# Gated RNN-LSTM stack with mixture-of-experts and conditioned low-rank adapter

A Trainium2 kernel in raw Bass, and a series of changes to it. Each change is traced through the code, then its result is given.

The kernel runs sixteen blocks of sixteen time steps: the tensor engine multiplies for the LSTM of block `it`, the RNN of block `it + 1` and the shared expert of block `it - 1`. The LSTM and expert weights arrive by DMA in `stage[0]` and `stage[1]` and are split, piece by piece, into fp16 high and low parts: the scalar engine writes the high part and counts `a_whi`, the vector engine writes the low part and counts `v_wlo`. Later phases route each sample through two chosen experts and then through a low-rank adapter built per sample. Every engine has its own instruction stream, and named semaphores with explicit counts order the reuse of SBUF slices and of the eight PSUM banks between engines.

## The inputs

The reference program's inputs, by name, type and shape:

~~~text
x: float32 [16, 256, 256]
cond_1024: float32 [16, 256]
L0_cond_Wx: float32 [256, 256]
L0_cond_Wh: float32 [256, 256]
L0_cond_b: float32 [256]
L1_cond_Wx: float32 [256, 1024]
L1_cond_Wh: float32 [256, 1024]
L1_cond_b: float32 [1024]
L2_cond_gate_w: float32 [768, 4]
L2_cond_gate_b: float32 [4]
L2_cond_time_w: float32 [256, 8]
L2_cond_time_b: float32 [8]
L2_cond_ew1: float32 [4, 256, 1024]
L2_cond_eb1: float32 [4, 1024]
L2_cond_ew2: float32 [4, 1024, 256]
L2_cond_eb2: float32 [4, 256]
L2_cond_sw1: float32 [256, 1024]
L2_cond_sb1: float32 [1024]
L2_cond_sw2: float32 [1024, 256]
L2_cond_sb2: float32 [256]
L3_cond_base_up: float32 [256, 256]
L3_cond_base_down: float32 [256, 256]
L3_cond_ln_gamma: float32 [256]
L3_cond_ln_beta: float32 [256]
L3_cond_W1: float32 [256, 256]
L3_cond_bias1: float32 [256]
L3_cond_W2: float32 [256, 8192]
L3_cond_bias2: float32 [8192]
~~~

## The kernel

This version passes the check below. Parts that the changes do not touch are left out, as marked.

~~~python
from contextlib import ExitStack
import concourse.bass as bass
import numpy as np
from concourse import mybir
F32 = mybir.dt.float32
F16 = mybir.dt.float16
I32 = mybir.dt.int32
ALU = mybir.AluOpType
ACT = mybir.ActivationFunctionType
AX_X = mybir.AxisListType.X
P = 128
B, T, D = 16, 256, 256
C = D // P
U = 16
NB = T // U
G = 8
H = 4
E = 4
SHARED = E
F = 1024
M = F // P
R = 8
K3 = 3 * R
Q = 4
HI, LO = 0, 1
S_RNN = 64.0
S_LSTM = 64.0
S_W1 = 256.0
S_W2 = 256.0
S_AD = 64.0
S_LOW = 8.0
HEAD, WRIST = T // 3, 2 * (T // 3)
SEGMENTS = [(0, HEAD), (HEAD, WRIST), (WRIST, T)]
FIG_TILES = [2, 3, 0, 1, 6, 7]
O_TILES = [4, 5]
def build_program(nc, a, out, scratch):
    ctx = ExitStack()
    with ctx:
        def sb(name, shape, dt):
            return ctx.enter_context(nc.sbuf_tensor(name, shape, dt))
        def sem(name):
            return ctx.enter_context(nc.semaphore(name))
        X = sb("X", [P, C, B, T], F32)
        XHL = sb("XHL", [P, 2, C, B, T], F16)
        WE = sb("WE", [P, 2 * (E + 1), 2, C * F], F16)
# ... lines 46 to 48 left out
        LW = seq[:, 0:8192].rearrange("p (h w c n) -> p h w c n", h=2, w=2, c=C)
        RW = seq[:, 8192:10240].rearrange("p (h w c n) -> p h w c n", h=2, w=2, c=C)
# ... lines 51 to 62 left out
        XR = seq[:, 10240:11264].rearrange("p (h c t b) -> p h c t b", h=2, c=C, t=U)
        XS = seq[:, 11264:12288].rearrange("p (g h c t b) -> p g h c t b", g=2, h=2, c=C, t=G)
        RH = sb("RH", [P, 2, 2, C, B], F16)
        rf = sb("rf", [P, 2, C, B], F32)
        x1s = sb("x1s", [P, 2, C, B], F32)
        LH = sb("LH", [P, 2, 2, C, B], F16)
# ... lines 69 to 76 left out
        GH = sb("GH", [P, 4, 2, 256], F16)
# ... lines 78 to 110 left out
        bank = [ctx.enter_context(nc.psum_tensor(f"bank{i}", [P, 512], F32)) for i in range(8)]
        FIG, OB = bank[0:2], bank[2:4]
        RB, HB, YB = bank[4], bank[5:7], bank[7]
# ... lines 114 to 126 left out
        oh, oh_s = late(2, E, B), late(2, E, B)
        wmask = late(E, 3, B)
        wprod = late(2, E, 3, B)
        wslot = late(2, 3, B)
        tmp_bm, b1sel = late(2, B, M), late(2, B, M)
        tmp_y = late(C, 3 * B)
        ybias = late(C, 3, B)
        idx_f = late(2, B)
        xhl_flat = XHL[:].rearrange("p h c b t -> p (h c b t)")
        xin = xhl_flat.bitcast(F32).rearrange("p (s b d) -> p s b d", s=2, b=B)
        w2_in = stage[1].rearrange("p (c n) -> p c n", c=C)
        dead = stage[0]
        down, up, upT = [dead[:, i * C * D:(i + 1) * C * D].rearrange("p (c n) -> p c n", c=C) for i in range(3)]
        low = [stage[1][0:K3, 512 * i:512 * (i + 1)].bitcast(F16) for i in range(4)]
        adead = WE[:].rearrange("p j h n -> p (j h n)")
        X3 = seq[:, 2 * place[0]:2 * place[0] + 4096].rearrange("p (s h c t) -> p s h c t", s=4, h=2, c=C)
        MH = adead[:, 6144:8192].rearrange("p (s h c t) -> p s h c t", s=2, h=2, c=C)
        fdead = adead[:, 8192:16384].bitcast(F32)
        weff_f = fdead[:, 0:2048].rearrange("p (s q c n) -> p s q c n", s=2, q=2, c=C)
        beside = 2 * place[0] + 4096
        assert beside + 3072 <= 12288
        weff_home = {(0, 0): seq[:, beside:beside + 1024], (1, 0): seq[:, beside + 1024:beside + 2048],
                     (0, 1): seq[:, beside + 2048:beside + 3072], (1, 1): adead[:, 0:1024]}
        weff = {at: home.rearrange("p (h c n) -> p h c n", h=2, c=C) for at, home in weff_home.items()}
        early_f = dead[:, 3 * C * D:4 * C * D].rearrange("p (c n) -> p c n", c=C)
        EARLY = ((0, 0), (0, 1), (1, 0))
        EARLY_PAIR = B // 2 - 2
        mid = fdead[:, 2048:3072].rearrange("p (s c t) -> p s c t", s=2, c=C)
        y4 = fdead[:, 3072:4096].rearrange("p (s k d) -> p s k d", s=2, k=2)
        names = """ld_stage0 ld_stage1 ld_small ld_first ld_cond ld_bias ld_rnn
            ld_x0 ld_x1 ld_x2 ld_x3 ld_x4 ld_x5 ld_x6 ld_x7
            ld_updown ld_low0 ld_low1 ld_low2 ld_low3 st_scratch st_out0 st_out1
            a_whi v_wlo g_const v_const pe_x a_x v_x
            pe_cond v_cond a_cond v_gate pe_gate a_gate v_xr v_x2p v_sum
            a_xr p_xr pe_rx pe_r a_rh  p_rlo p_x1 p_x1h p_x1l
            ld_gate_bias p_gate_bias a_fig_seed a_o_seed pe_fig pe_o a_fig v_ig v_c2 a_tc v_hh v_h2 v_hl v_x2
            pe_h a_g v_gh v_gl pe_d v_y
            pe_mod v_seg v_oh v_wm v_idx v_ln a_ln v_own p_b1 p_bias pe_w2 v_low a_low v_lowlo ld_bias2
            pe_ad v_ad v_x3 pe_e0 pe_e1 v_e0 v_e1 a_e0 a_e1 v_w0 v_w1 a_x3 p_x3
            pe_id pe_mid a_mid v_mid pe_out a_out""".split()
        s = {n: sem(n) for n in names}
        block = ctx.enter_context(nc.Block())
        PIECE = 256
        N_RNN, N_LSTM, N_MATRIX = 1, 16, 8
        LSTM_SPLIT = N_RNN + N_LSTM
        SHARED_SPLIT = LSTM_SPLIT + 2 * N_MATRIX
        ALL_SPLIT = SHARED_SPLIT + 2 * E * N_MATRIX
        def rnn_piece():
            flat = lambda t: t.rearrange("p w c n -> p (w c n)")
            return flat(rnn_raw), S_RNN, flat(RW[:, HI]), flat(RW[:, LO])
# ... lines 177 to 181 left out
        def shared_piece(i):
            w, at = i // N_MATRIX, slice(i % N_MATRIX * PIECE, (i % N_MATRIX + 1) * PIECE)
            j = 2 * SHARED + w
            return stage[w][:, at], (S_W1, S_W2)[w], WE[:, j, HI, at], WE[:, j, LO, at]
        def expert_piece(j, i):
            at = slice(i * PIECE, (i + 1) * PIECE)
            part_ = lambda h: WE[:, bass.ds(j, 1), h, at].rearrange("p o n -> p (o n)")
            return stage[0][:, at], S_W1, part_(HI), part_(LO)
        EXPERT_WINDOWS = (2, 4, 5, 6, 7, 9, 11, 12)
        def x_tiles(half, i):
            return X[:, i % C, 4 * (i // C):4 * (i // C) + 4, half * P:(half + 1) * P]
        def in_slot(b, slot):
            return b * 8 + (16 - 8 * slot)
        def in_quarter(b, r):
            return b * 4 + (16 - 4 * r)
        cols = lambda name, k: a[name].rearrange("(m p) -> p m", p=P)
        def small_tables(engine):
# ... lines 199 to 207 left out
            for dst, src in small:
                engine.dma_start(dst, src).then_inc(s["ld_small"], 16)
        def adapter_steps(engine, step):
            first, turns = 3, 2
# ... lines 212 to 219 left out
        def _(sp):
            with nc.allow_non_contiguous_dma(reason="small tables, once"):
                sp.dma_start(cond[:, :], a["cond_1024"]).then_inc(s["ld_cond"], 16)
                wide = lambda w: w.rearrange("(c p) n -> p c n", p=P)
                def load_x(half, quarter):
# ... lines 225 to 229 left out
                for w, name in enumerate(("L0_cond_Wx", "L0_cond_Wh")):
                    sp.dma_start(rnn_raw[:, w], wide(a[name])).then_inc(s["ld_rnn"], 16)
                sp.wait_ge(s["g_const"], 3)
                for row in (0, 32):
                    sp.dma_start(bias_rows[row:row + 1, 0:4 * D],
                                 a["L1_cond_b"].rearrange("(a n) -> a n", a=1)).then_inc(s["ld_bias"], 16)
                    sp.dma_start(bias_rows[row:row + 1, 4 * D:5 * D],
                                 a["L0_cond_b"].rearrange("(a n) -> a n", a=1)).then_inc(s["ld_bias"], 16)
                for w, name in enumerate(("L1_cond_Wx", "L1_cond_Wh")):
                    sp.dma_start(stage[w][:, :].rearrange("p (c n) -> p c n", c=C), wide(a[name])
                                 ).then_inc(s[f"ld_stage{w}"], 16)
                for quarter in range(4):
                    load_x(1, quarter)
                for i, tile in enumerate(FIG_TILES + O_TILES):
                    sp.dma_start(gate_bias[:, i:i + 1], a["L1_cond_b"][tile * P:(tile + 1) * P].rearrange("(p o) -> p o", o=1)
                                 ).then_inc(s["ld_gate_bias"], 16)
                small_tables(sp)
                sp.wait_ge(s["v_wlo"], N_RNN + N_LSTM // 2)
                sp.dma_start(stage[0][:, :].rearrange("p (c n) -> p c n", c=C), wide(a["L2_cond_sw1"])
                             ).then_inc(s["ld_stage0"], 16)
                sp.wait_ge(s["v_wlo"], LSTM_SPLIT)
                sp.dma_start(stage[1][:, :].rearrange("p (m n) -> p m n", m=M), wide(a["L2_cond_sw2"])
                             ).then_inc(s["ld_stage1"], 16)
                for j in range(2 * E):
                    def load_expert():
                        sp.wait_ge(s["v_wlo"], SHARED_SPLIT + j * N_MATRIX if j else LSTM_SPLIT + N_MATRIX)
                        src = a[("L2_cond_ew1", "L2_cond_ew2")[j % 2]][j // 2]
                        sp.dma_start(stage[0][:, :].rearrange("p (c n) -> p c n", c=(C, M)[j % 2]), wide(src)
                                     ).then_inc(s["ld_stage0"], 16)
                    if j == 0:
                        load_expert()
                        sp.wait_ge(s["v_wlo"], SHARED_SPLIT)
                    else:
                        sp.wait_ge(s["pe_w2"], j)
                        sp.wait_ge(s["v_low"], j)
                    for t in range(4):
                        at = j * 1024 + t * LOW_N
                        sp.dma_start(low_bias[32 * t:32 * t + 32, :],
                                     a["L3_cond_bias2"][at:at + LOW_N].partition_broadcast(2 * B)
                                     ).then_inc(s["ld_bias2"], 16)
                    sp.dma_start(w2_in, wide(a["L3_cond_W2"])[:, :, j * 1024:(j + 1) * 1024]
                                 ).then_inc(s["ld_stage1"], 16)
                    if j > 0:
                        load_expert()
                sp.wait_ge(s["v_wlo"], ALL_SPLIT)
                for dst, name in ((down, "L3_cond_base_down"), (up, "L3_cond_base_up")):
                    sp.dma_start(dst, wide(a[name])).then_inc(s["ld_updown"], 16)
                sp.wait_ge(s["a_low"], Q * C)
                sp.wait_ge(s["v_lowlo"], Q * C)
                for g in range(Q * C):
                    for place, h in enumerate((HI, LO, HI) if g // C in LEFT else (HI, HI, LO)):
                        for t in range(4):
                            at = g % C * P + t * LOW_D
                            dst = scratch[place, :, g // C, at:at + LOW_D].rearrange("(b r) d -> b r d", r=R)
                            sp.dma_start(dst, rows[32 * t:32 * t + B, h, g]).then_inc(s["st_scratch"], 16)
                sp.wait_ge(s["st_scratch"], N_SCRATCH)
            def load_low(b, r):
                sp.dma_start(low[r], scratch[:, bass.ds(b * R, R), :, :].rearrange("h r q d -> h r (q d)")
                             ).then_inc(s[f"ld_low{r}"], 16)
            def store_out(b, slot):
                sp.wait_ge(s["a_out"], b * 2 + 2)
                sp.dma_start(out[bass.ds(b, 1), :, :].rearrange("o (k p) d -> p (o k) d", p=P),
                             y4[:, slot]).then_inc(s[f"st_out{slot}"], 16)
            def step(b, r, prev, this, next1, next2):
                if not isinstance(b, int) or b + 4 < B:
                    sp.wait_ge(s["pe_e1"], b + 1)
                    load_low(b + 4, r)
# ... lines 297 to 304 left out
        def _(pool):
# ... lines 306 to 347 left out
            TT = nc.gpsimd.tensor_tensor
            steps = 0
            for e in range(E):
                hot = oh[:, :, e].rearrange("p k (b o) -> p k b o", o=1).to_broadcast([P, 2, B, M])
                row = eb1[:, e].rearrange("p (k b m) -> p k b m", k=1, b=1).to_broadcast([P, 2, B, M])
                TT(tmp_bm if e else b1sel, hot, row, ALU.mult).then_inc(s["p_b1"], 1)
                steps += 1
                pool.wait_ge(s["p_b1"], steps)
# ... lines 356 to 362 left out
            for e in range(E):
                w = wmask[:, e].rearrange("p (o s) b -> p o (s b)", o=1).to_broadcast([P, C, 3 * B])
                row = eb2[:, e].rearrange("p (c o) -> p c o", o=1).to_broadcast([P, C, 3 * B])
                TT(tmp_y if e else flat, w, row, ALU.mult).then_inc(s["p_bias"], 1)
                steps += 1
                pool.wait_ge(s["p_bias"], steps)
# ... lines 369 to 378 left out
            def step(b, r, prev, this, next1, next2):
                if next2:
                    x3_lo(b + 2, (r + 2) % 4)
            def x3_lo(b, slot):
                pool.wait_ge(s["a_x3"], b + 1)
                x = X[:, :, bass.ds(b, 1), :].rearrange("p c o t -> p c (o t)")
                TT(X3[:, slot, LO], x, X3[:, slot, HI], ALU.subtract).then_inc(s["p_x3"], 1)
# ... lines 386 to 389 left out
        def _(act):
            act.sem_inc(s["a_g"], M)
            with nc.allow_non_contiguous_dma(reason="small tables, once"):
                for dst, src in ((gamma[:, :], a["L3_cond_ln_gamma"].partition_broadcast(B)),
                                 (beta[:, :], a["L3_cond_ln_beta"].partition_broadcast(B)),
                                 (bias1[:, :], cols("L3_cond_bias1", C)),
                                 (AW1[:, :, :], a["L3_cond_W1"].rearrange("(c p) n -> p c n", p=P))):
                    act.dma_start(dst, src).then_inc(s["ld_first"], 16)
            act.wait_ge(s["v_ln"], 1)
            nc.scalar.activation(st[:, 1:2], st[:, 3:4], ACT.Sqrt).then_inc(s["a_ln"], 1)
            def weight_hi(piece):
                view, scale, hi, _lo = piece
                nc.scalar.activation(hi, view, ACT.Copy, scale=scale).then_inc(s["a_whi"], 1)
            def x_first_half(i):
                act.wait_ge(s["pe_x"], i + 1)
                nc.scalar.activation(x_tiles(0, i), bank[i % 4][:, :].rearrange("p (b t) -> p b t", b=4), ACT.Copy
                                     ).then_inc(s["a_x"], 1)
# ... lines 407 to 409 left out
            nc.scalar.activation(XR[:, HI, 0], X[:, 0, :, 0:U].rearrange("p b t -> p t b"), ACT.Copy
                                 ).then_inc(s["a_xr"], 1)
            act.wait_ge(s["ld_rnn"], 32)
            weight_hi(rnn_piece())
            for m in range(C):
                if m == 0:
                    act.wait_ge(s["pe_cond"], 3)
                    act.wait_ge(s["ld_first"], 16 * N_FIRST)
                hid = bank[4][:, 64 + m * B:64 + (m + 1) * B].rearrange("p (o b) -> p o b", o=1).to_broadcast([P, 2, B])
                nc.scalar.activation(hidT[:, m], hid, ACT.Gelu,
# ... lines 420 to 442 left out
            def lstm_cell(blk, u):
                n = blk * U + u
                act.wait_ge(s["v_c2"], n + 1)
                nc.scalar.activation(tc[:], c2[:], ACT.Tanh, scale=0.5).then_inc(s["a_tc"], 1)
# ... lines 447 to 458 left out
            def x_hi(blk, c):
                act.wait_ge(s["pe_rx"], blk)
                nc.scalar.activation(XR[:, HI, c], X[:, c, :, blk * U:(blk + 1) * U].rearrange("p b t -> p t b"),
                                     ACT.Copy).then_inc(s["a_xr"], 1)
# ... lines 463 to 485 left out
            def block_steps(it, first, last, matrix=False):
                for u in range(U):
                    lstm_gates(it, u)
                    if not last:
                        rnn_step(it + 1, u)
                    lstm_cell(it, u)
                    seeds(it, u, last)
                    if not first:
                        for kind, m in FILL[u]:
                            if kind == "h":
                                shared_gelu(it * M + m, m)
                    if it < NB - 2 and u in X_HI:
                        x_hi(it + 2, X_HI.index(u))
                    for i in SHARED_PIECES[u] if first else ():
                        if i % N_MATRIX == 0:
                            act.wait_ge(s[f"ld_stage{i // N_MATRIX}"], 32)
                        if i == 0:
                            act.wait_ge(s["v_const"], 6)
                        weight_hi(shared_piece(i))
                    if matrix and u == HI_WINDOW:
                        low_hi(it - 1)
                    if matrix and u in EXPERT_WINDOWS:
                        i = EXPERT_WINDOWS.index(u)
                        if i == 0:
                            act.wait_ge(s["ld_stage0"], it * 16 + 32)
                        weight_hi(expert_piece(it - 1, i))
            def low_hi(g):
                act.wait_ge(s["v_low"], g + 1)
                nc.scalar.activation(rows[:, HI, bass.ds(g, 1)].rearrange("p o r d -> p d (o r)"),
                                     low_f[:].rearrange("p (d r) -> p d r", r=R), ACT.Copy, scale=S_LOW
                                     ).then_inc(s["a_low"], 1)
            block_steps(0, True, False)
            for it in range(1, 2 * E + 1):
                block_steps(it, False, False, matrix=True)
            for it in range(2 * E + 1, NB - 1):
                block_steps(it, False, False)
            block_steps(NB - 1, False, True)
            for m in range(M):
                shared_gelu(NB * M + m, m)
                if m == 1:
# ... lines 526 to 529 left out
            def x3_hi(b, slot):
                if not isinstance(b, int) or b >= 4:
                    act.wait_ge(s["pe_id"], b - 3)
                nc.scalar.activation(X3[:, slot, HI], X[:, :, bass.ds(b, 1), :].rearrange("p c o t -> p c (o t)"),
                                     ACT.Copy).then_inc(s["a_x3"], 1)
            def weff_hi(n, b, slot, first):
# ... lines 536 to 538 left out
                src = early_f if (n, b) in EARLY else weff_f[:, slot, n]
                nc.scalar.activation(weff[slot, n][:, HI], src, ACT.Copy).then_inc(s[f"a_e{n}"], 1)
            def routed_pair(i):
                for n in range(4 * M):
# ... lines 543 to 550 left out
            for i in range(B // 2 - 1):
                routed_pair(i)
            act.wait_ge(s["v_x3"], 6 + 6 * 2)
            for b in range(2):
                x3_hi(b, b)
# ... lines 556 to 581 left out
        def _(dve):
# ... lines 583 to 586 left out
            def free(ins):
                own[0] += 1
                ins.then_inc(s["v_own"], 1)
            def link(ins):
                free(ins)
                dve.wait_ge(s["v_own"], own[0])
            V = nc.vector
            def weight_lo(n, piece):
                view, scale, hi, lo = piece
                dve.wait_ge(s["a_whi"], n + 1)
                V.scalar_tensor_tensor(lo, view, scale, hi, ALU.mult, ALU.subtract).then_inc(s["v_wlo"], 1)
            def x_out(half, i):
                dve.wait_ge(s["pe_x"], half * 8 + i + 1)
                V.tensor_copy(x_tiles(half, i), x_bank[half][i % 4][:, :].rearrange("p (b t) -> p b t", b=4)
                              ).then_inc(s["v_x"], 1)
# ... lines 602 to 604 left out
            V.memset(c2[:], 0.0).then_inc(s["v_const"], 1)
            dve.wait_ge(s["ld_cond"], 16)
            link(V.reduce_sum(st[:, 0:1], cond[:, :], AX_X))
            link(V.tensor_scalar(st[:, 1:2], st[:, 0:1], 1.0 / D, None, ALU.mult))
# ... lines 609 to 625 left out
            x_out(0, 3)
            dve.wait_ge(s["ld_first"], 16 * N_FIRST)
            link(V.scalar_tensor_tensor(ln[:, :], ln[:, :], st[:, 0:1], gamma[:, :], ALU.mult, ALU.mult))
            V.tensor_tensor(ln[:, :], ln[:, :], beta[:, :], ALU.add).then_inc(s["v_ln"], 1)
# ... lines 630 to 632 left out
            V.tensor_copy(lnT[:].rearrange("p c b -> p (c b)"), bank[4][:, C * B:2 * C * B]).then_inc(s["v_cond"], 1)
            dve.wait_ge(s["ld_bias"], 64)
            dve.wait_ge(s["v_const"], 4)
            def bias_parts(lo, hi_, scale):
# ... lines 637 to 642 left out
            def x_lo(blk, c):
                dve.wait_ge(s["a_xr"], 2 * blk + c)
                V.tensor_tensor(XR[:, LO, c], X[:, c, :, blk * U:(blk + 1) * U].rearrange("p b t -> p t b"),
                                XR[:, HI, c], ALU.subtract).then_inc(s["v_xr"], 1)
            def split_x2(blk, piece):
                at = bass.ds(blk * U, U)
                if piece == 0:
                    dve.wait_ge(s["v_x2"], blk * U + U)
                    V.tensor_copy(xhl[:, HI, :, at], xcb[:, :, at]).then_inc(s["v_x2p"], 1)
                elif piece == 1:
                    dve.wait_ge(s["v_x2p"], blk * 2 + 1)
                    V.tensor_tensor(xhl[:, LO, :, at], xcb[:, :, at], xhl[:, HI, :, at], ALU.subtract
                                    ).then_inc(s["v_x2p"], 1)
                else:
                    half = slice((piece - 2) * B, (piece - 1) * B)
                    V.reduce_sum(blocksum[:, half, bass.ds(blk, 1)], xcb[:, half, at], AX_X).then_inc(s["v_sum"], 1)
            def split_last(part_):
                lo, hi_, at = ((0, 12, 0), (12, U, 2))[part_]
                t = slice((NB - 1) * U + lo, (NB - 1) * U + hi_)
                dve.wait_ge(s["v_x2"], (NB - 1) * U + hi_)
                V.tensor_copy(xhl[:, HI, :, t], xcb[:, :, t]).then_inc(s["v_x2p"], 1)
                dve.wait_ge(s["v_x2p"], (NB - 1) * 2 + at + 1)
                V.tensor_tensor(xhl[:, LO, :, t], xcb[:, :, t], xhl[:, HI, :, t], ALU.subtract
                                ).then_inc(s["v_x2p"], 1)
            def add_y(blk):
                dve.wait_ge(s["pe_d"], blk * M + 2 * M)
                at = bass.ds(blk * U, U)
                V.scalar_tensor_tensor(xcb[:, :, at], YB[:, :].rearrange("p (a t) -> p a t", t=U), 1 / S_W2,
                                       xcb[:, :, at], ALU.mult, ALU.add).then_inc(s["v_y"], 1)
            def shared_lo(tile, m):
                dve.wait_ge(s["a_g"], tile + 1)
                V.tensor_tensor(GH[:, m % 4, LO], gel[:, m % 2], GH[:, m % 4, HI], ALU.subtract
                                ).then_inc(s["v_gl"], 1)
# ... lines 676 to 733 left out
            def seg_sums():
                dve.wait_ge(s["v_sum"], 2 * (NB - 1))
                for seg, (lo, hi_) in enumerate(((0, cut[0]), (cut[0] + 1, cut[1]), (cut[1] + 1, NB - 1))):
                    free(V.reduce_sum(segsum[:, seg, :], blocksum[:, :, lo:hi_], AX_X))
# ... lines 738 to 742 left out
            def means():
                tail = segsum[:, 2:3, :].to_broadcast([P, 2, C * B])
                link(V.tensor_tensor(gate_in[:, 1:3], segsum[:, 0:2], tail, ALU.add))
                link(V.tensor_tensor(gate_in[:, 0], gate_in[:, 1], segsum[:, 1], ALU.add))
# ... lines 747 to 751 left out
            def silu_cond():
                dve.wait_ge(s["a_cond"], 3)
                link(V.scalar_tensor_tensor(silu[:], tcond[:], 1.0, cond2[:], ALU.add, ALU.mult))
                V.tensor_scalar(silu[:], silu[:], 0.25, None, ALU.mult).then_inc(s["v_seg"], 1)
# ... lines 756 to 770 left out
            def add_bias(g):
                dve.wait_ge(s["pe_w2"], g + 1)
                dve.wait_ge(s["ld_bias2"], g * 64 + 64)
                V.tensor_tensor(low_f[:], low_bank, low_bias[:], ALU.add).then_inc(s["v_low"], 1)
            def low_lo(g):
                dve.wait_ge(s["a_low"], g + 1)
# ... lines 777 to 779 left out
            def block_steps(it, first, last, xr, matrix=False):
                for u in range(U):
                    lstm_step(it, u)
                    if last and u in extras:
                        extras[u]()
                    if not first:
                        for k in range(4):
                            if u == (0 if last else SPLIT_WINDOWS[k]):
                                split_x2(it - 1, k)
                        for kind, m in FILL[u]:
                            if kind == "h":
                                shared_lo(it * M + m, m)
                    for i in SHARED_PIECES[u] if first else ():
                        weight_lo(LSTM_SPLIT + i, shared_piece(i))
                    if matrix and u == ADD_WINDOW:
                        add_bias(it - 1)
                    if matrix and u == LO_WINDOW:
                        low_lo(it - 1)
                    if matrix and u in EXPERT_WINDOWS:
                        i = EXPERT_WINDOWS.index(u)
                        weight_lo((it - 1) * N_MATRIX + (SHARED_SPLIT + i), expert_piece(it - 1, i))
                    if xr and u in X_LO:
                        x_lo(it + 2, X_LO.index(u))
                    if last and u == U - 4:
                        split_last(0)
                    if not first and u == (U - 2 if last else U - 1):
                        add_y(it - 1)
            block_steps(0, True, False, True)
            dve.wait_ge(s["ld_small"], 16 * N_SMALL)
            for it in range(1, 2 * E + 1):
                block_steps(it, False, False, True, matrix=True)
# ... lines 811 to 829 left out
            def split_next():
                m = next(tail_tile)
                shared_lo(NB * M + m, m)
# ... lines 833 to 861 left out
            def chosen():
                link(V.tensor_tensor(w_be, oh[:, 0], oh[:, 1], ALU.add))
                link(V.tensor_tensor(w_be, w_be, pr, ALU.mult))
            def weight_sums():
                link(V.reduce_sum(g1, last_e(w_be), AX_X))
                link(V.tensor_scalar(g1, g1, 1e-8, None, ALU.add))
            def weights():
                link(V.reciprocal(g2, g1))
                link(V.tensor_tensor(w_be, w_be, every(g2), ALU.mult))
# ... lines 871 to 876 left out
            def slot_products():
                for k in range(2):
                    free(V.tensor_tensor(wprod[:, k], by_seg(oh_s[:, k]), wmask, ALU.mult))
                dve.wait_ge(s["v_own"], own[0])
            def slot_weights():
                for k in range(2):
                    free(V.reduce_sum(wslot[:, k], wprod[:, k].rearrange("p e s b -> p s b e"), AX_X))
                dve.wait_ge(s["v_own"], own[0])
            def up_scaled():
                dve.wait_ge(s["pe_ad"], 1)
                V.tensor_scalar(upT[:].rearrange("p c n -> p (c n)"), bank[5][:, :], S_AD, None, ALU.mult
                                ).then_inc(s["v_ad"], 1)
            def down_scaled():
                V.tensor_scalar(down, down, S_AD, None, ALU.mult).then_inc(s["v_ad"], 1)
            def routed_split(i, n):
                split_g((NB + 1) * M + i * (4 * M) + n, n)
            def routed_out(b, k, seg):
                lo, hi_ = SEGMENTS[seg]
                if seg == 0:
# ... lines 896 to 898 left out
                    else:
                        dve.wait_ge(s["v_x3"], 6 + b * 6 + 3)
                x = X[:, :, bass.ds(b, 1), lo:hi_].rearrange("p c o t -> p (c o) t")
                V.scalar_tensor_tensor(
                    x, [YB, bank[6]][k][:, :].rearrange("p (c t) -> p c t", c=C)[:, :, lo:hi_],
                    wslot[:, k, seg, bass.ds(b, 1)], x, ALU.mult, ALU.add).then_inc(s["v_x3"], 1)
            def add_eff(n, b, slot, first):
                dve.wait_ge(s[f"pe_e{n}"], b + 1)
# ... lines 907 to 974 left out
        def _(pe):
            MM = nc.tensor.matmul
            def three(out_, w, x, start, stop=False):
                MM(out_, w(HI), x(HI), start=start, stop=False, skip_group_check=True)
                MM(out_, w(LO), x(HI), start=False, stop=False, skip_group_check=True)
                return MM(out_, w(HI), x(LO), start=False, stop=stop, skip_group_check=True)
            pe.sem_inc(s["pe_h"], M)
            pe.sem_inc(s["pe_d"], M)
            pe.wait_ge(s["g_const"], 5)
            pe.wait_ge(s["ld_cond"], 16)
            for c in range(C):
                last = nc.tensor.transpose(bank[4][:, c * B:(c + 1) * B], cond[:, c * P:(c + 1) * P], idf[0:B, 0:B])
            last.then_inc(s["pe_cond"], 1)
            def transpose_x(half, i):
                if i % C == 0:
                    pe.wait_ge(s[f"ld_x{half * 4 + i // C}"], 16)
                if half == 0 and i >= 4:
                    pe.wait_ge(s["v_x" if i % 2 else "a_x"], (i - 4) // 2 + 1)
                elif half == 1 and i < 4:
                    pe.wait_ge(s["v_x"], 4)
# ... lines 995 to 1009 left out
            pe.wait_ge(s["v_cond"], 3)
            pe.wait_ge(s["ld_first"], 16 * N_FIRST)
            for m in range(C):
                for c in range(C):
# ... lines 1014 to 1016 left out
            def rnn_x(blk):
                if blk:
                    pe.wait_ge(s["v_xr"], blk * 2 + 2)
                else:
                    pe.wait_ge(s["v_xr"], 2)
                    pe.wait_ge(s["p_xr"], 1)
                for m in range(C):
                    z = RB[:, m * 256:(m + 1) * 256]
                    MM(z, bias_pad[:, 4 * D + m * P:4 * D + (m + 1) * P], ones_pad[:, 0:256],
                       start=(m == 0), stop=False, skip_group_check=True)
                    for c in range(C):
                        last = three(z, lambda h: RW[:, h, 0, c, m * P:(m + 1) * P],
                                     lambda h: XR[:, h, c].rearrange("p t b -> p (t b)"), False)
                last.then_inc(s["pe_rx"], 1)
# ... lines 1031 to 1048 left out
            def lstm_step(blk, u):
                n = blk * U + u
                old = (u + 1) % 2
                def tile_at(bank_, steps, i, tile):
                    at = i * steps * B + u % steps * B
                    return bank_[:, at:at + B], tile
# ... lines 1055 to 1058 left out
                for gates, done in ((fig, "pe_fig"), (o, "pe_o")):
                    for z, tile in gates:
                        for c in range(C):
                            for h in (HI, LO):
                                MM(z, LW[:, h, 1, c, tile * P:(tile + 1) * P], LH[:, old, HI, c],
                                   start=False, stop=False, skip_group_check=True)
                    if gates is fig and (not isinstance(n, int) or n > 0):
                        pe.wait_ge(s["v_hl"], n)
                    for z, tile in gates:
# ... lines 1068 to 1070 left out
                    last.then_inc(s[done], 1)
            def hidden(tile, w, x, bank_, free):
                free()
                for c in range(C):
                    last = three(bank_[:, 0:256], lambda h: w(h, c), lambda h: x(h, c), c == 0, c == C - 1)
                last.then_inc(s["pe_h"], 1)
            def down_(tile, j, w, first, last_, ybank):
                pe.wait_ge(s["v_gl"], tile + 1)
                for c in range(C):
                    last = three(ybank[:, c * 256:(c + 1) * 256], lambda h: w(h, c),
                                 lambda h: GH[:, j % 4, h], first and c == 0, last_)
                last.then_inc(s["pe_d"], 1)
            def shared_hidden(blk, m):
                tile = blk * M + (M + m)
                def free():
                    if m == 0:
                        pe.wait_ge(s["v_x2p"], blk * 2 + (4 if blk == NB - 1 else 2))
                    pe.wait_ge(s["a_g"], tile - 1)
                hidden(tile, lambda h, c: SW1[:, h, c, m * P:(m + 1) * P],
                       lambda h, c: XHL[:, h, c, :, bass.ds(blk * U, U)], HB[m % 2], free)
            def shared_down(blk, m):
                if m == 0:
                    pe.wait_ge(s["v_y"], blk + 1)
                down_(blk * M + (M + m), m, lambda h, c: SW2[:, h, m, c * P:(c + 1) * P],
                      m == 0, m == M - 1, YB)
            def low_rank(g, c, tile):
                if c == 0:
                    pe.wait_ge(s["ld_stage1"], g * 16 + 48)
                    pe.wait_ge(s["a_g"], tile + 1)
                for t in range(4):
                    last = MM(low_bank[32 * t:32 * t + 32, :], hidT[:, c].rearrange("p o b -> p (o b)"),
                              w2_in[:, c, t * LOW_N:(t + 1) * LOW_N], start=(c == 0), stop=(c == C - 1),
                              skip_group_check=True)
                if c == C - 1:
                    last.then_inc(s["pe_w2"], 1)
            def lstm_x(bank_, i, tile, group, steps, fresh):
                n = (steps.stop - steps.start) * B
                z = bank_[:, i * n:(i + 1) * n]
                if fresh:
                    MM(z, bias_pad[:, tile * P:(tile + 1) * P], ones_pad[:, 0:n], start=(i == 0), stop=False,
                       skip_group_check=True)
                for c in range(C):
                    three(z, lambda h: LW[:, h, 0, c, tile * P:(tile + 1) * P],
                          lambda h: XS[:, group, h, c, steps].rearrange("p t b -> p (t b)"), False)
            def fig_x(turn, i):
                part_ = turn % (U // H)
                if i == 0 and turn >= 2:
                    pe.wait_ge(s["a_fig_seed"], turn - 1)
                lstm_x(FIG[part_ % 2], i, FIG_TILES[i], part_ * H // G, slice(part_ * H % G, part_ * H % G + H),
                       turn < 2)
            def o_x(turn, i):
                if i == 0 and turn >= 2:
                    pe.wait_ge(s["a_o_seed"], turn - 1)
                lstm_x(OB[turn % 2], i, O_TILES[i], turn % 2, slice(0, G), turn < 2)
            pe.wait_ge(s["v_wlo"], N_RNN)
            pe.wait_ge(s["v_const"], 5)
            pe.wait_ge(s["v_cond"], 3)
            pe.wait_ge(s["a_cond"], 2)
            rnn_x(0)
            for r in range(U):
# ... lines 1131 to 1133 left out
                if r >= FIG_STEP:
                    if r == FIG_STEP:
                        pe.wait_ge(s["p_x1l"], H)
                        pe.wait_ge(s["v_wlo"], N_RNN + N_LSTM // 2)
                        pe.wait_ge(s["v_const"], 6)
                    fig_x(0, r - FIG_STEP)
# ... lines 1140 to 1142 left out
            for i in range(C):
                o_x(0, i)
            pe.wait_ge(s["v_wlo"], LSTM_SPLIT)
            pe.wait_ge(s["v_x"], 12)
            def modulation():
# ... lines 1148 to 1171 left out
            def block_steps(it, first, last, rx, matrix=False):
                for u in range(U):
                    lstm_step(it, u)
                    if not last:
                        rnn_step(it + 1, u)
                    elif u == 7:
                        modulation()
                    elif u == 11:
                        logits()
                    if u == 0:
                        pe.wait_ge(s["p_x1l"], it * U + U)
                    part_ = (u // H + 1) % (U // H)
                    if part_ > 0 or not last:
                        if u == U - H:
                            pe.wait_ge(s["p_x1l"], it * U + (U + G))
                        for i in ((0, 1), (2,), (3, 4), (5,))[u % H]:
                            fig_x(it * (U // H) + u // H + 1, i)
                    if u == 0:
                        for i in range(C):
                            o_x(2 * it + 1, i)
                    if u == U - 1 and not last:
                        for i in range(C):
                            o_x(2 * it + 2, i)
                    if not first:
                        for kind, m in FILL[u]:
                            if kind == "h":
                                shared_hidden(it - 1, m)
                            else:
                                shared_down(it - 1, m)
                    if matrix:
                        if u in LOW_WINDOWS:
                            done = [m for kind, m in sum(FILL[:u], []) if kind == "h" and m % 2 == 0][-1]
                            low_rank(it - 1, LOW_WINDOWS.index(u), (it - 1) * M + (M + done))
                if rx:
                    pe.wait_ge(s["a_rh"], it * U + 2 * U)
                    rnn_x(it + 2)
            block_steps(0, True, False, True)
            pe.wait_ge(s["v_wlo"], SHARED_SPLIT)
            for it in range(1, 2 * E + 1):
                block_steps(it, False, False, True, matrix=True)
            for it in range(2 * E + 1, NB - 2):
                block_steps(it, False, False, True)
            block_steps(NB - 2, False, False, False)
            block_steps(NB - 1, False, True, False)
            for j in range(M + 2):
                if j < M:
                    shared_hidden(NB - 1, j)
                if j == 0:
                    last_logits()
                if j == 1:
                    spread_logits()
                if j >= 2:
                    shared_down(NB - 1, j - 2)
# ... lines 1225 to 1231 left out
            pe.wait_ge(s["v_idx"], 1)
            pe.wait_ge(s["v_wlo"], ALL_SPLIT)
            we = WE[:].rearrange("p j h n -> p (j h n)")
            def expert_of(b, k):
                return pe.value_load(idx[0:1, k, bass.ds(b, 1)], min_val=0, max_val=E - 1)
# ... lines 1237 to 1242 left out
            def routed_down(b, j, expert):
                k, m = j // M, j % M
                if m == 0:
                    pe.wait_ge(s["v_x3"], b * 6 + 3 + 3 * k)
                down_((NB + 1) * M + b * (2 * M) + j, j,
                      lambda h, c: we[:, bass.ds(expert * (4 * M * D) + (((2 + h) * M + m) * D + c * P), P)],
# ... lines 1249 to 1265 left out
            def matrix(n, b, slot, first):
                lq, rq = ((2, 3), (1, 0))[n]
                if n == 0:
                    pe.wait_ge(s[f"ld_low{slot}"], in_quarter(b, slot))
                if not first:
                    pe.wait_ge(s[f"v_e{n}"], b)
                for c in range(C):
                    last = MM(bank[4 + n][:, c * 256:(c + 1) * 256], low[slot][:, lq * D + c * P:lq * D + (c + 1) * P],
                              low[slot][:, rq * D:(rq + 1) * D], start=(c == 0), stop=True, skip_group_check=True)
                last.then_inc(s[f"pe_e{n}"], 1)
            first = expert_of(0, 0)
            for j in range(2):
                routed_hidden(0, j, first)
            for i in range(B // 2 - 1):
                routed_pair(i, False)
            routed_pair(B // 2 - 1, True)
            def step(b, r, prev, this, next1, next2):
                slot = r % 2
                if this:
                    pe.wait_ge(s["p_x3"], b + 1)
                    pe.wait_ge(s["v_w0"], b + 1)
                    if b == 1:
                        pe.wait_ge(s["v_x3"], 6 + 6 * B)
                    if b >= 2:
                        pe.wait_ge(s["a_mid"], b * 2 - 2)
                    for m in range(C):
                        for c in range(C):
                            last = three(mid_bank[slot][m][:, 0:256],
                                         lambda h: weff[slot, 0][:, h, c, m * P:(m + 1) * P],
                                         lambda h: X3[:, r, h, c, :], c == 0, c == C - 1)
                        last.then_inc(s["pe_mid"], 1)
                if next2:
                    matrix(0, b + 2, (r + 2) % 4, False)
                if next1:
                    matrix(1, b + 1, (r + 1) % 4, False)
                if prev:
                    if not isinstance(b, int) or b >= 2:
                        pe.wait_ge(s["a_out"], b * 2 - 2)
                    for tt in range(2):
# ... lines 1305 to 1317 left out
FILL = [[] for _ in range(U)]
# ... lines 1319 to 1321 left out
N_SCRATCH = 16 * Q * C * 3 * 4
N_FIRST, N_SMALL = 4, 14
LSTM_PIECES = [0, 0, 2, 2] + [1] * 12
X_STEPS = list(range(4, 12))
X_HI_FIRST, X_LO_FIRST = (11, 12), (13, 14)
X_HI, X_LO = (4, 6), (8, 10)
FIG_STEP = 10
SPLIT_WINDOWS = (0, 0, 3, 13)
SHARED_PIECES = [(u,) for u in range(U - 2)] + [(U - 2, U - 1), ()]
LOW_N = 256
LOW_D = LOW_N // R
LOW_WINDOWS = (12, 13)
ADD_WINDOW, HI_WINDOW, LO_WINDOW = 14, 14, 15
LEFT = (1, 2)
GELU_TANH_SET = "gelu_apprx_tanh_and_others"
GELU_SET = "gelu_and_others"
def kernel(**inputs):
# ... lines 1339 to 1343 left out
    for name, value in inputs.items():
        v = _np.ascontiguousarray(value)
        arrays[f"in_{name}"] = v
        aps[name] = nc.dram_tensor(f"in_{name}", v.shape, mybir.dt.from_np(v.dtype), kind="ExternalInput").ap()
    out = nc.dram_tensor("out", (B, T, D), F32, kind="ExternalOutput").ap()
    scratch = nc.dram_tensor("scratch", (3, B * R, Q, D), F16, kind="Internal").ap()
# ... lines 1350 to 1353 left out
~~~

## The check

Each version is built for the chip and then run in the instruction-level simulator with its race detector on. The run must end, and the outputs must be finite and agree with the reference within bounds. A version can fail by a data race (a PSUM bank conflict among them), a semaphore race, a deadlock, NaN or inf, wrong values, a read of memory that it has not written, or a refusal by the build. The simulator fills memory that was never written with NaN and refuses most reads of bytes that still belong to an earlier tile.

## Change 1, to the kernel above

~~~diff
--- before.py
+++ after.py
@@ -153,7 +153,7 @@
         EARLY_PAIR = B // 2 - 2
         mid = fdead[:, 2048:3072].rearrange("p (s c t) -> p s c t", s=2, c=C)
         y4 = fdead[:, 3072:4096].rearrange("p (s k d) -> p s k d", s=2, k=2)
-        names = """ld_stage0 ld_stage1 ld_small ld_first ld_cond ld_bias ld_rnn
+        names = """ld_stage0 ld_stage1 ld_e0 ld_e1 ld_e2 ld_e3 ld_e4 ld_e5 ld_e6 ld_e7 ld_small ld_first ld_cond ld_bias ld_rnn
             ld_x0 ld_x1 ld_x2 ld_x3 ld_x4 ld_x5 ld_x6 ld_x7
             ld_updown ld_low0 ld_low1 ld_low2 ld_low3 st_scratch st_out0 st_out1
             a_whi v_wlo g_const v_const pe_x a_x v_x
@@ -250,27 +250,46 @@
                 sp.wait_ge(s["v_wlo"], LSTM_SPLIT)
                 sp.dma_start(stage[1][:, :].rearrange("p (m n) -> p m n", m=M), wide(a["L2_cond_sw2"])
                              ).then_inc(s["ld_stage1"], 16)
-                for j in range(2 * E):
-                    def load_expert():
-                        sp.wait_ge(s["v_wlo"], SHARED_SPLIT + j * N_MATRIX if j else LSTM_SPLIT + N_MATRIX)
-                        src = a[("L2_cond_ew1", "L2_cond_ew2")[j % 2]][j // 2]
-                        sp.dma_start(stage[0][:, :].rearrange("p (c n) -> p c n", c=(C, M)[j % 2]), wide(src)
-                                     ).then_inc(s["ld_stage0"], 16)
-                    if j == 0:
-                        load_expert()
-                        sp.wait_ge(s["v_wlo"], SHARED_SPLIT)
+                def load_piece(i):
+                    j, k = divmod(i, N_MATRIX)
+                    sp.wait_ge(s["v_wlo"], SHARED_SPLIT + i + 1 - N_MATRIX if j else LSTM_SPLIT + k + 1)
+                    src = a[("L2_cond_ew1", "L2_cond_ew2")[j % 2]][j // 2]
+                    at = slice(k * PIECE, (k + 1) * PIECE)
+                    if j % 2 == 0:
+                        c, cols_ = divmod(k * PIECE, F)
+                        src = src[c * P:(c + 1) * P, cols_:cols_ + PIECE]
                     else:
-                        sp.wait_ge(s["pe_w2"], j)
-                        sp.wait_ge(s["v_low"], j)
-                    for t in range(4):
-                        at = j * 1024 + t * LOW_N
-                        sp.dma_start(low_bias[32 * t:32 * t + 32, :],
-                                     a["L3_cond_bias2"][at:at + LOW_N].partition_broadcast(2 * B)
-                                     ).then_inc(s["ld_bias2"], 16)
-                    sp.dma_start(w2_in, wide(a["L3_cond_W2"])[:, :, j * 1024:(j + 1) * 1024]
+                        src = src[k * P:(k + 1) * P, :]
+                    sp.dma_start(stage[0][:, at], src).then_inc(s[f"ld_e{k}"], 16)
+                def load_low_part(j, k):
+                    if k == 0:
+                        if j == 0:
+                            sp.wait_ge(s["v_wlo"], SHARED_SPLIT)
+                        else:
+                            sp.wait_ge(s["pe_w2"], j)
+                            sp.wait_ge(s["v_low"], j)
+                        for t in range(4):
+                            at = j * 1024 + t * LOW_N
+                            sp.dma_start(low_bias[32 * t:32 * t + 32, :],
+                                         a["L3_cond_bias2"][at:at + LOW_N].partition_broadcast(2 * B)
+                                         ).then_inc(s["ld_bias2"], 16)
+                    at = slice(k * LOW_N, (k + 1) * LOW_N)
+                    sp.dma_start(w2_in[:, :, at], wide(a["L3_cond_W2"])[:, :, j * 1024 + k * LOW_N:j * 1024 + (k + 1) * LOW_N]
                                  ).then_inc(s["ld_stage1"], 16)
-                    if j > 0:
-                        load_expert()
+                total = 2 * E * N_MATRIX
+                for i in range(N_MATRIX):
+                    load_piece(i)
+                for k in range(4):
+                    load_low_part(0, k)
+                ahead = N_MATRIX
+                for it in range(1, NB - 1):
+                    for k in range(8):
+                        if ahead < total:
+                            load_piece(ahead)
+                            ahead += 1
+                        if it < 2 * E and k == 8 - 1:
+                            for q in range(4):
+                                load_low_part(it, q)
                 sp.wait_ge(s["v_wlo"], ALL_SPLIT)
                 for dst, name in ((down, "L3_cond_base_down"), (up, "L3_cond_base_up")):
                     sp.dma_start(dst, wide(a[name])).then_inc(s["ld_updown"], 16)
@@ -506,8 +525,7 @@
                         low_hi(it - 1)
                     if matrix and u in EXPERT_WINDOWS:
                         i = EXPERT_WINDOWS.index(u)
-                        if i == 0:
-                            act.wait_ge(s["ld_stage0"], it * 16 + 32)
+                        act.wait_ge(s[f"ld_e{i}"], 16 * it)
                         weight_hi(expert_piece(it - 1, i))
             def low_hi(g):
                 act.wait_ge(s["v_low"], g + 1)
@@ -1083,6 +1101,8 @@
             def shared_hidden(blk, m):
                 tile = blk * M + (M + m)
                 def free():
+                    if blk == 0 and m == 0:
+                        pe.wait_ge(s["v_wlo"], LSTM_SPLIT + N_MATRIX)
                     if m == 0:
                         pe.wait_ge(s["v_x2p"], blk * 2 + (4 if blk == NB - 1 else 2))
                     pe.wait_ge(s["a_g"], tile - 1)
@@ -1091,11 +1111,13 @@
             def shared_down(blk, m):
                 if m == 0:
                     pe.wait_ge(s["v_y"], blk + 1)
+                    if blk == 0:
+                        pe.wait_ge(s["v_wlo"], SHARED_SPLIT)
                 down_(blk * M + (M + m), m, lambda h, c: SW2[:, h, m, c * P:(c + 1) * P],
                       m == 0, m == M - 1, YB)
             def low_rank(g, c, tile):
                 if c == 0:
-                    pe.wait_ge(s["ld_stage1"], g * 16 + 48)
+                    pe.wait_ge(s["ld_stage1"], g * 64 + 96)
                     pe.wait_ge(s["a_g"], tile + 1)
                 for t in range(4):
                     last = MM(low_bank[32 * t:32 * t + 32, :], hidT[:, c].rearrange("p o b -> p (o b)"),
@@ -1206,7 +1228,6 @@
                     pe.wait_ge(s["a_rh"], it * U + 2 * U)
                     rnn_x(it + 2)
             block_steps(0, True, False, True)
-            pe.wait_ge(s["v_wlo"], SHARED_SPLIT)
             for it in range(1, 2 * E + 1):
                 block_steps(it, False, False, True, matrix=True)
             for it in range(2 * E + 1, NB - 2):
~~~

The change splits each expert load into eight `load_piece` transfers on `ld_e0` to `ld_e7`, splits each `w2_in` load into four, and moves the PE's `SHARED_SPLIT` wait into `shared_hidden` and `shared_down`. Two things are to be checked: whether each `load_piece` overwrites its slice of `stage[0]` only after that slice's last reader, and whether every PE read of `SW1` and `SW2` follows its split.

`weight_lo(n, piece)` waits for `a_whi` at n + 1 and then adds one to `v_wlo`, so a count of n + 1 says both readers of piece n have finished. For k below 8, `shared_piece(k)` reads slice k as piece `LSTM_SPLIT + k`, and the first eight loads wait for `LSTM_SPLIT + k + 1`. Afterwards slice k holds `expert_piece(j - 1, k)`, piece 33 + i - 8, and the load waits for `SHARED_SPLIT + i + 1 - N_MATRIX`, which is that piece's completion. One load per slice is in flight, so `16 * it` on `ld_e{i}` identifies it.

Pieces 0 to 7 split `L2_cond_sw1` and take `v_wlo` to 25; pieces 8 to 15 split `L2_cond_sw2` and take it to 33. For block 0, `shared_hidden` waits for 17 + 8 = 25 beside its `v_x2p` wait, and `shared_down` waits for 33. All sixteen splits sit in the first `block_steps`, so neither wait needs later PE work. In `low_rank`, `g * 64 + 96` is 32 plus four parts of 16 for each group through `g`.

Verdict: it passes the check.

Result: the version passed the check.

## Change 2, on top of change 1

~~~diff
--- before.py
+++ after.py
@@ -1117,7 +1117,7 @@
                       m == 0, m == M - 1, YB)
             def low_rank(g, c, tile):
                 if c == 0:
-                    pe.wait_ge(s["ld_stage1"], g * 64 + 96)
+                    pe.wait_ge(s["ld_stage1"], g * 16 + 48)
                     pe.wait_ge(s["a_g"], tile + 1)
                 for t in range(4):
                     last = MM(low_bank[32 * t:32 * t + 32, :], hidT[:, c].rearrange("p o b -> p (o b)"),
@@ -1228,6 +1228,7 @@
                     pe.wait_ge(s["a_rh"], it * U + 2 * U)
                     rnn_x(it + 2)
             block_steps(0, True, False, True)
+            pe.wait_ge(s["v_wlo"], SHARED_SPLIT)
             for it in range(1, 2 * E + 1):
                 block_steps(it, False, False, True, matrix=True)
             for it in range(2 * E + 1, NB - 2):
~~~

The change sets the `ld_stage1` threshold in `low_rank` to `g * 16 + 48` and adds a PE wait for `v_wlo` at `SHARED_SPLIT` after the first `block_steps`. Two things are to be checked: whether the `ld_stage1` threshold implies that all four parts of `w2_in` for `g` have landed, and whether `v_wlo` can reach `SHARED_SPLIT` without PE work queued behind the wait.

`ld_stage1` receives 16 from `L1_cond_Wh` and 16 from `L2_cond_sw2`, then 16 from each `load_low_part(j, k)`. The four parts for `g = 0` carry it from 32 to 96. Only `k == 0` waits, so all four transfers can be in flight together. `low_rank` at `g = 0` waits for 48, sixteen engine completions out of sixty-four.

The page "DMA: Bandwidth & Descriptors" of the Trainium skill states that each participating engine posts its own +1 and that transfers sharing a semaphore can fill each other's count. Four engines through all four parts give 48 while twelve engines have landed nothing. Even a complete part 0 serves only `t = 0`; the matmul for `t = 3` reads columns 768 to 1023 of `w2_in`, which part 3 loads.

The sixteen shared pieces all lie in the first block of the scalar and vector engines, and the added `v_wlo` wait follows the PE's own first block, so 33 needs nothing queued behind it. The wait for 48 lets `low_rank` read `w2_in` while its loads are still landing.

Verdict: it fails with a semaphore race.

Result: the version failed with a semaphore race.

~~~text
SemaphoreRace: PE (I-16300) waits for semaphore $101 ld_stage1 >= 48, which can be met by SP (I-117) (incremented it to 48) and also by SP (I-120) (incremented it to 96): on hardware the wait may pass after either.
~~~

## Change 3, on top of change 1

~~~diff
--- before.py
+++ after.py
@@ -153,7 +153,7 @@
         EARLY_PAIR = B // 2 - 2
         mid = fdead[:, 2048:3072].rearrange("p (s c t) -> p s c t", s=2, c=C)
         y4 = fdead[:, 3072:4096].rearrange("p (s k d) -> p s k d", s=2, k=2)
-        names = """ld_stage0 ld_stage1 ld_e0 ld_e1 ld_e2 ld_e3 ld_e4 ld_e5 ld_e6 ld_e7 ld_small ld_first ld_cond ld_bias ld_rnn
+        names = """ld_stage0 ld_stage1 ld_small ld_first ld_cond ld_bias ld_rnn
             ld_x0 ld_x1 ld_x2 ld_x3 ld_x4 ld_x5 ld_x6 ld_x7
             ld_updown ld_low0 ld_low1 ld_low2 ld_low3 st_scratch st_out0 st_out1
             a_whi v_wlo g_const v_const pe_x a_x v_x
@@ -260,7 +260,7 @@
                         src = src[c * P:(c + 1) * P, cols_:cols_ + PIECE]
                     else:
                         src = src[k * P:(k + 1) * P, :]
-                    sp.dma_start(stage[0][:, at], src).then_inc(s[f"ld_e{k}"], 16)
+                    sp.dma_start(stage[0][:, at], src).then_inc(s["ld_stage0"], 16)
                 def load_low_part(j, k):
                     if k == 0:
                         if j == 0:
@@ -525,7 +525,7 @@
                         low_hi(it - 1)
                     if matrix and u in EXPERT_WINDOWS:
                         i = EXPERT_WINDOWS.index(u)
-                        act.wait_ge(s[f"ld_e{i}"], 16 * it)
+                        act.wait_ge(s["ld_stage0"], 32 + 16 * ((it - 1) * N_MATRIX + i + 1))
                         weight_hi(expert_piece(it - 1, i))
             def low_hi(g):
                 act.wait_ge(s["v_low"], g + 1)
~~~

The change removes `ld_e0` to `ld_e7`, lets every `load_piece` transfer increment `ld_stage0`, and has the activation engine wait for a running total there. Two things are to be checked: whether `ld_stage0` at that total implies that the very piece `weight_hi` reads has landed, and whether the base of 32 equals what the earlier loads into `stage[0]` add.

Every `load_piece` now adds 16 to `ld_stage0`. The first eight wait for `v_wlo` at 18 to 25, counts that the first block's shared pieces supply, and none of them waits for an expert piece to be read. All eight can be in flight together, carrying `ld_stage0` from 32 to 160. At `it = 1`, `i = 0` the scalar engine waits for 32 + 16 * 1 = 48 and then reads `stage[0][:, 0:256]`.

Each of these transfers covers 128 partitions and so runs on sixteen engines, each posting its own +1; the Trainium skill's page "DMA: Bandwidth & Descriptors" says one semaphore per in-flight slot is needed for that reason. Two engines that have finished all eight pieces post sixteen increments and bring the count to 48, while fourteen engines have landed nothing of piece 0.

The base is right: `L1_cond_Wx` and `L2_cond_sw1` add 16 each, making 32. A correct total still does not name the piece, so `weight_hi(expert_piece(0, 0))` can start on a slice whose load is unfinished.

Verdict: it fails with a semaphore race.

Result: the version failed with a semaphore race.

~~~text
SemaphoreRace: Activation (I-3002) waits for semaphore $100 ld_stage0 >= 48, which can be met by SP (I-97) (incremented it to 48) and also by SP (I-111) (incremented it to 160): on hardware the wait may pass after either.
~~~
